# A change to a kernel

A Trainium2 kernel in Tile for eight cores. Each change is traced through the code before it is run; then its result is given, and at the end why.

## The inputs

From the reference program:

~~~python
kernel_name = 'mk_conv_seq_d2_conv_nchw256_8c8d96'
~~~

The reference program's inputs, by name, type and shape, before any split over the cores:

~~~text
x: bfloat16 [4, 256, 64, 64]
L0_conv_w1: bfloat16 [128, 256, 7, 7]
L0_conv_b1: bfloat16 [128]
L0_conv_w2: bfloat16 [49, 128, 1, 1]
L0_conv_b2: bfloat16 [49]
L1_conv_w1: bfloat16 [64, 256, 1, 1]
L1_conv_g1: bfloat16 [64]
L1_conv_b1: bfloat16 [64]
L1_conv_w2: bfloat16 [64, 64, 3, 3]
L1_conv_g2: bfloat16 [64]
L1_conv_b2: bfloat16 [64]
L1_conv_w3: bfloat16 [256, 64, 1, 1]
L1_conv_g3: bfloat16 [256]
L1_conv_b3: bfloat16 [256]
~~~

## The kernel

This version passes the check below.

~~~python
from contextlib import ExitStack
import ml_dtypes
import numpy as np
from concourse import bass, mybir
from concourse.kernels.custom_comms.operand import get_peer_info
from concourse.libnrt import ArmIdentity
BF = mybir.dt.bfloat16
F32 = mybir.dt.float32
ALU = mybir.AluOpType
ACT = mybir.ActivationFunctionType
ET = mybir.EngineType
AX = mybir.AxisListType
EPS = 1e-5
PAIRS = [((1, 1), (1, 2)), ((2, 1), (2, 2)), ((1, 3), (2, 3)), ((3, 1), (3, 2)), ((3, 3),)]
NT = {1: 4, 2: 4, 3: 3}
BOTH, TOP, BOT = 0, 1, 2
PHASE = {
    (0, 0): [(0, BOTH), (1, BOTH)],
    (0, 1): [(0, BOT), (1, BOT), (2, BOTH)],
    (1, 0): [(1, BOTH), (3, BOTH)],
    (1, 1): [(1, BOT), (2, BOT), (3, BOT), (4, BOTH)],
}
def input_shard_spec():
    return {"x": (("core_a", "core_b"), None, None, None)}
def _consts():
    bf = ml_dtypes.bfloat16
    ident = np.eye(128, dtype=np.float32)
    zsel = np.zeros((128, 8, 15, 32), np.float32)
    for u in range(7):
        for v in range(7):
            for s in range(8):
                for wi in range(32):
                    if (wi - s + 3) % 8 == v:
                        zsel[u * 7 + v, s, u + 4, wi] = 1
    mask = np.zeros((128, 2, 16), np.float32)
    for q in range(128):
        for fw in range(2):
            for wl in range(16):
                mask[q, fw, wl] = abs(q % 32 - (2 * wl + fw)) <= 3
    fold = np.zeros((128, 3, 49), np.float32)
    for k in range(49):
        fold[k, BOTH, k] = fold[64 + k, BOTH, k] = 1
        fold[k, TOP, k] = 1
        fold[64 + k, BOT, k] = 1
    cb = np.concatenate([ident, mask.reshape(128, 32), fold.reshape(128, 147)], 1).astype(bf)
    f2 = np.tile(np.eye(64, dtype=np.float32), (2, 2))
    selp = np.zeros((128, 3), np.float32)
    for r in range(8):
        selp[2 * r, 0], selp[2 * r, 1], selp[2 * r + 1, 2] = 1 / 16, -1 / 16, 1 / 16
    sel3 = np.zeros((128, 6), np.float32)
    for r in range(8):
        for m in range(2):
            n = 1 / 8 if m == 0 else 1 / 16384
            sel3[4 * r + 2 * m, 3 * m], sel3[4 * r + 2 * m, 3 * m + 1] = n, -n
            sel3[4 * r + 2 * m + 1, 3 * m + 2] = n
    cf = np.concatenate([ident, f2, selp, sel3], 1).astype(np.float32)
    hm = np.ones((2, 128, 2), np.float32)
    hm[0, 64:, 0] = 0
    hm[1, :64, 1] = 0
    return cb, cf, zsel[:49].reshape(49, -1).astype(bf), hm
def kernel(tc, ins, outs):
    nc = tc.nc
    out = outs[0]
    es = ExitStack()
    cb_np, cf_np, z_np, hm_np = _consts()
    cb_d = nc.inline_tensor(cb_np, name="cbf")
    cf_d = nc.inline_tensor(cf_np, name="cf32")
    z_d = nc.inline_tensor(z_np, name="zsel")
    hm_d = nc.inline_tensor(hm_np, name="hmask")
    by_logical = {ArmIdentity(k, n=128).logical: ArmIdentity(k, n=128) for k in range(128)}
    pid = nc.partition_id()
    half = pid % 2
    pp = es.enter_context(tc.sbuf_pool(name="persist", bufs=1))
    R = [pp.tile([128, 8, 512], BF, name=f"recv{k}") for k in range(8)]
    ev = [pp.tile([16 if i < 2 else 32, 128], F32, name=f"every{i}") for i in range(3)]
    EH = [pp.tile([128, 64], F32, name=f"eh{i}") for i in range(2)]
    cc = es.enter_context(
        tc.collective(
            replica_groups=[list(range(8))],
            shared_outs=[t[:] for t in (*R, *ev, *EH)],
            sems=12,
        )
    )
    sem_st, sem_halo, sem_r = cc.sems[0:3], cc.sems[3], cc.sems[4:12]
    cb = pp.tile([128, 128 + 32 + 147], BF, name="cb")
    cf = pp.tile([128, 256 + 9], F32, name="cf")
    zs = pp.tile([49, 8, 15, 32], BF, name="zs")
    hmask = pp.tile([128, 2], F32, name="hmask_t")
    ident = cb[:, 0:128]
    mask = cb[:, 128:160].rearrange("p (a b) -> p a b", a=2)
    fold = cb[:, 160:307].rearrange("p (a b) -> p a b", a=3)
    identf, foldf, selp, sel3 = cf[:, 0:128], cf[:, 128:256], cf[:, 256:259], cf[:, 259:265]
    xT = pp.tile([128, 4, 6, 256], BF, name="xT")
    w2T = pp.tile([128, 64], BF, name="w2T")
    w2Tp = pp.tile([128, 128], BF, name="w2Tp")
    bcol = pp.tile([128, 1], F32, name="bcol")
    w1cT = pp.tile([128, 2, 64], BF, name="w1cT")
    w3T = pp.tile([128, 256], BF, name="w3T")
    w3z = pp.tile([128, 2, 256], BF, name="w3z")
    WB = pp.tile([128, 2, 3, 128], BF, name="WB")
    gb = pp.tile([128, 8], F32, name="gb")
    wp = es.enter_context(tc.sbuf_pool(name="wpool", bufs=2))
    dp = es.enter_context(tc.sbuf_pool(name="dpool", bufs=1))
    ps = es.enter_context(tc.psum_pool(name="ps", bufs=1))
    psB = es.enter_context(tc.psum_pool(name="psB", bufs=3))
    def bank(name, dt=F32):
        return psB.tile([128, 512 if dt == F32 else 1024], dt, name=name, tag="b")
    acc = {}
    wz = pp.tile([128, 512], BF, name="wz")
    epst = pp.tile([128, 1], F32, name="epst")
    def warm(n):
        b = bank("warm")
        for _ in range(n):
            nc.tensor.matmul(b[:], wz[:, 0:128], wz[:], start=True, stop=True)
    early_cm = tc.sbuf_pool(name="early", bufs=1)
    ep = early_cm.__enter__()
    xr = ep.tile([128, 2, 44, 64], BF, name="xr")
    ras = [[dp.tile([128, 11, 2, 76], BF, name=f"ra{a}_{m}") for a in range(3)] for m in range(2)]
    xc = ep.tile([128, 4, 24, 32], BF, name="xc")
    ms = tc.manual_schedule(engines={ET.PE, ET.DVE, ET.Activation, ET.SP})
    ms.__enter__()
    for h in range(2):
        nc.vector.memset(xr[:, :, 38 * h : 38 * h + 6, :], 0.0)
    for t in ras[0] + ras[1]:
        nc.gpsimd.memset(t[:, :, :, 0:6], 0.0)
        nc.gpsimd.memset(t[:, :, :, 70:76], 0.0)
    for r in (0, 23):
        nc.gpsimd.memset(xc[:, :, r, :], 0.0)
    x = ins["x"]
    def load_x(m):
        nc.sync.dma_start(
            out=xr[:, m, bass.ds(6 - 6 * half, 38), :],
            in_=x[0, m * 128 : m * 128 + 128, bass.ds(half * 26, 38), :],
        )
    w1d = ins["L0_conv_w1"]
    w1t = [ep.tile([128, 128, 49], BF, name="w1raw", bufs=2) for _ in range(2)]
    def load_w1(m, c0, c1):
        nc.sync.dma_start(
            out=w1t[m][:, c0:c1].rearrange("o c t -> o (c t)"),
            in_=w1d[:, m * 128 + c0 : m * 128 + c1].rearrange("o c u v -> o (c u v)"),
        )
    w2raw = ep.tile([49, 128], BF, name="w2raw")
    b1c = ep.tile([128, 1], BF, name="b1c")
    b2c = ep.tile([128, 1], BF, name="b2c")
    nc.vector.memset(wz[:], 0.0)
    nc.vector.memset(epst[:], EPS)
    nc.vector.memset(w2T[:], 0.0)
    nc.vector.memset(w2Tp[:], 0.0)
    nc.vector.memset(b2c[:], 0.0)
    load_w1(0, 0, 64)
    nc.scalar.dma_start(out=cb[:], in_=cb_d[:, :])
    nc.scalar.dma_start(out=w2raw[:], in_=ins["L0_conv_w2"].rearrange("k o a b -> k (o a b)"))
    load_x(0)
    load_w1(0, 64, 128)
    load_x(1)
    load_w1(1, 0, 128)
    nc.sync.dma_start(out=b1c[:], in_=ins["L0_conv_b1"].rearrange("(o a) -> o a", a=1))
    nc.sync.dma_start(out=b2c[64:113, :], in_=ins["L0_conv_b2"].rearrange("(o a) -> o a", a=1))
    nc.sync.dma_start(out=zs[:].rearrange("p a b c -> p (a b c)"), in_=z_d[:, :])
    nc.sync.dma_start(out=cf[:], in_=cf_d[:, :])
    nc.sync.dma_start(out=hmask[:], in_=hm_d[bass.ds(half, 1), :, :].rearrange("a p c -> p (a c)"))
    w1c = ep.tile([64, 256], BF, name="w1c")
    nc.sync.dma_start(out=w1c[:], in_=ins["L1_conv_w1"].rearrange("o c a b -> o (c a b)"))
    w2c = ep.tile([64, 64, 9], BF, name="w2c")
    nc.sync.dma_start(
        out=w2c[:].rearrange("o i t -> o (i t)"), in_=ins["L1_conv_w2"].rearrange("o i a b -> o (i a b)")
    )
    w3c = ep.tile([128, 2, 64], BF, name="w3c")
    nc.sync.dma_start(out=w3c[:], in_=ins["L1_conv_w3"].rearrange("(m o) c a b -> o m (c a b)", m=2))
    gbr = ep.tile([128, 8], BF, name="gbr")
    for i, nm in enumerate(("g1", "b1", "g2", "b2")):
        for h in range(2):
            nc.sync.dma_start(
                out=gbr[h * 64 : h * 64 + 64, i : i + 1],
                in_=ins["L1_conv_" + nm].rearrange("(o a) -> o a", a=1),
            )
    for i, nm in enumerate(("g3", "b3")):
        nc.sync.dma_start(
            out=gbr[:, 4 + 2 * i : 6 + 2 * i], in_=ins["L1_conv_" + nm].rearrange("(m o) -> o m", m=2)
        )
    nc.gpsimd.memset(WB[:], 0.0)
    nc.gpsimd.memset(w3z[:], 0.0)
    dummy = ep.tile([128, 1], F32, name="dummy")
    nc.scalar.copy(dummy[:], epst[:])
    warm(9)
    pw = bank("pw2", BF)
    nc.tensor.transpose(pw[:, 0:49], w2raw[:, :], ident[0:49, 0:49])
    warm(12)
    nc.vector.tensor_copy(w2T[:, 0:49], pw[:, 0:49])
    nc.vector.tensor_copy(w2Tp[:, 64:113], pw[:, 0:49])
    def make_bias():
        pb = bank("pbias")
        nc.tensor.matmul(pb[:, 0:1], w2Tp[:], b1c[:], start=True, stop=True)
        nc.vector.tensor_tensor(bcol[:], pb[:, 0:1], b2c[:], ALU.add)
    W = {}
    G = {}
    def fuse(m, groups=range(7)):
        if groups[0] == 0:
            W[m] = wp.tile([128, 49, 64], BF, name="W")
            nc.gpsimd.memset(W[m][:, :, 49:64], 0.0)
        w = W[m]
        for t0 in (8 * g for g in groups):
            n = min(8, 49 - t0)
            if m == 0 and t0 >= 24:
                b = ps.tile([128, 512], F32, name="pfuse0", tag=f"acc{t0 // 8 - 2}")
            elif m == 1 and t0 % 16:
                b = ps.tile([128, 512], F32, name="pfuse1", tag=f"acc{3 + t0 // 16 % 2}")
            else:
                b = bank("pfuse")
            for t in range(n):
                nc.tensor.matmul(
                    b[:, t * 64 : t * 64 + 49], w1t[m][:, :, t0 + t], w2T[:, 0:49], start=True, stop=True
                )
            dst = w[:, t0 : t0 + n, 0:49]
            src = b[:, 0 : n * 64].rearrange("p (t k) -> p t k", k=64)[:, :, 0:49]
            if (t0 // 8) % 2:
                nc.vector.tensor_copy(dst, src)
            else:
                nc.scalar.copy(dst, src)
    def fuse_sums(m, part):
        w = W[m] if part == 0 else G[m][0]
        wv = w[:].rearrange("p (u v) k -> p u v k", u=7)
        if part == 0:
            g12 = wp.tile([128, 4, 3, 64], BF, name="G12")
            G[m] = (w, g12)
            for mu in range(4):
                nc.vector.tensor_tensor(g12[:, mu], wv[:, 2 * mu, 0:6:2], wv[:, 2 * mu, 1:6:2], ALU.add)
            W[m] = lambda a, b, mu, mv: (
                wv[:, 2 * mu, 2 * mv] if b == 1 else (wv[:, 2 * mu, 6] if mv == 3 else g12[:, mu, mv])
            )
            return
        g12 = G[m][1]
        wu2 = wp.tile([128, 3, 7, 64], BF, name="WU2")
        g32 = wp.tile([128, 3, 3, 64], BF, name="G32")
        g22 = wp.tile([128, 3, 3, 64], BF, name="G22")
        for mu in range(3):
            nc.vector.tensor_tensor(wu2[:, mu], wv[:, 2 * mu], wv[:, 2 * mu + 1], ALU.add)
        for mu in range(3):
            nc.vector.tensor_tensor(g22[:, mu], wu2[:, mu, 0:6:2], wu2[:, mu, 1:6:2], ALU.add)
        for mu in range(3):
            nc.vector.tensor_tensor(
                g32[:, mu], wv[:, 2 * mu + 1, 0:6:2], wv[:, 2 * mu + 1, 1:6:2], ALU.add
            )
        def g(a, b, mu, mv):
            if a == 2:
                if mu == 3:
                    return g(1, b, 3, mv)
                if b == 2:
                    return g22[:, mu, mv] if mv < 3 else wu2[:, mu, 6]
                return wu2[:, mu, 2 * mv + (b == 3)]
            u = 2 * mu + (a == 3)
            if b == 2:
                if mv == 3:
                    return wv[:, u, 6]
                return (g12 if a == 1 else g32)[:, mu, mv]
            return wv[:, u, 2 * mv + (b == 3)]
        W[m] = g
    D = {}
    def rows(m, a):
        xm = xr[:, m].rearrange("p (i f) w -> p i f w", f=4)
        t = ras[m][a - 1]
        if a == 1:
            nc.vector.tensor_tensor(t[:, :, :, 6:70], xm[:, :, 0:2, :], xm[:, :, 2:4, :], ALU.subtract)
        elif a == 2:
            nc.scalar.copy(t[:, :, :, 6:70], xm[:, :, 2:4, :])
        else:
            nc.vector.tensor_tensor(
                t[:, 0:10, :, 6:70], xm[:, 1:11, 0:2, :], xm[:, 0:10, 2:4, :], ALU.subtract
            )
    def cols(m, a, b):
        d = dp.tile([128, 11, 4, 19], BF, name=f"D{a}{b}" + (f"_{m}" if 3 in (a, b) else ""))
        n = 11 if a < 3 else 10
        src = ras[m][a - 1][:, 0:n].rearrange("p i h w -> p (i h) w").rearrange("p g (j f) -> p g f j", f=4)
        dst = d[:, 0:n].rearrange("p i (h w) j -> p (i h) w j", h=2)
        def tap(off, cnt=19):
            return src[:, :, off % 4 : off % 4 + 2, off // 4 : off // 4 + cnt]
        if b == 1:
            nc.vector.tensor_tensor(dst, tap(0), tap(2), ALU.subtract)
        else:
            nc.vector.tensor_tensor(dst[:, :, :, 0:18], tap(4, 18), tap(2, 18), ALU.subtract)
        D[m, a, b] = d
    def moving(m, a, b, mu, mv):
        if b != 2:
            return D[m, a, b][:, mu : mu + 8, :, mv : mv + 16]
        v = ras[m][a - 1][:].rearrange("p i h (j f) -> p (i h) f j", f=4)
        return v[:, 2 * mu : 2 * mu + 16, 2:4, mv : mv + 16]
    def compact(m):
        xm = xr[:, m].rearrange("p (r h) (w f) -> p r h f w", h=2, f=2)
        xcv = xc[:].rearrange("p (h f) r w -> p h f r w", h=2)
        for h in range(2):
            nc.gpsimd.tensor_copy(
                xcv[:, h, :, 1:23, :].rearrange("p f r w -> p r f w"), xm[:, :, h, :, :]
            )
    def make_xT(m, cs=range(4)):
        for c in cs:
            b = bank("pxT", BF)
            for k in range(6):
                nc.tensor.transpose(
                    b[:, k * 128 : k * 128 + 128],
                    xc[:, c, 4 * k : 4 * k + 4, :].rearrange("p r w -> p (r w)"),
                    ident,
                )
            dst = xT[:, c, :, m * 128 : m * 128 + 128]
            src = b[:, 0:768].rearrange("p (k c) -> p k c", k=6)
            if c % 2:
                nc.vector.tensor_copy(dst, src)
            else:
                nc.scalar.copy(dst, src)
    def accv(k, h, b):
        v = acc[k][h * 64 : h * 64 + 64, :]
        if b == 2:
            return v.rearrange("p (g f j) -> p g f j", f=2, j=16)
        return v.rearrange("p (i c j) -> p i c j", c=4, j=16)
    def conv(m, k, lo=0, hi=None):
        if k not in acc:
            acc[k] = ps.tile([128, 512], F32, name=f"acc{k}", tag=f"acc{k}")
        pr = PAIRS[k]
        if len(pr) == 2:
            a0, a1 = pr
            s0 = [(0, a0, mu, mv) for mu in range(NT[a0[0]]) for mv in range(NT[a0[1]])]
            s1 = [(1, a1, mu, mv) for mu in range(NT[a1[0]]) for mv in range(NT[a1[1]])]
            seq = []
            for i in range(max(len(s0), len(s1))):
                seq += s0[i : i + 1] + s1[i : i + 1]
        else:
            s = [(pr[0], mu, mv) for mu in range(3) for mv in range(3)]
            seq = [(i % 2, p, mu, mv) for i, (p, mu, mv) in enumerate(s)]
        last = {h: max(i for i, q in enumerate(seq) if q[0] == h) for h in range(2)}
        seen = set()
        for i, (h, (a, b), mu, mv) in enumerate(seq):
            if not lo <= i < (len(seq) if hi is None else hi):
                seen.add(h)
                continue
            nc.tensor.matmul(
                accv(k, h, b),
                W[m](a, b, mu, mv),
                moving(m, a, b, mu, mv),
                start=(m == 0 and h not in seen),
                stop=(m == 1 and i == last[h]),
            )
            seen.add(h)
    rows(0, 1)
    rows(0, 2)
    cols(0, 1, 1)
    fuse(0)
    fuse_sums(0, 0)
    cols(0, 2, 1)
    fuse_sums(0, 1)
    conv(0, 0)
    ms.__exit__(None, None, None)
    pe_only = es.enter_context(ExitStack())
    pe_only.enter_context(tc.manual_schedule(engines={ET.PE}))
    conv(0, 1)
    rows(1, 1)
    cols(1, 1, 1)
    rows(1, 2)
    cols(1, 2, 1)
    compact(0)
    for i in range(4):
        fuse(1, range(2 * i, min(7, 2 * i + 2)))
        make_xT(0, (i,))
    fuse_sums(1, 0)
    fuse_sums(1, 1)
    conv(1, 0)
    compact(1)
    make_bias()
    make_xT(1)
    cols(0, 1, 3)
    cols(0, 2, 3)
    rows(0, 3)
    rows(1, 3)
    nc.vector.tensor_copy(gb[:], gbr[:])
    pw1 = bank("pw1c", BF)
    for m in range(2):
        nc.tensor.transpose(pw1[:, m * 64 : m * 64 + 64], w1c[:, m * 128 : m * 128 + 128], ident[0:64, 0:64])
    nc.scalar.copy(w1cT[:].rearrange("p m o -> p (m o)"), pw1[:, 0:128])
    w2d = ep.tile([64, 9, 2, 64], BF, name="w2d")
    for h in range(2):
        nc.gpsimd.tensor_copy(w2d[:, :, h, :], w2c[:].rearrange("o i t -> o t i"))
    pw2 = bank("pw2c", BF)
    for t in range(9):
        nc.tensor.transpose(
            pw2[:, t * 64 : t * 64 + 64], w2d[:, t].rearrange("o h i -> o (h i)"), ident[0:64, 0:64]
        )
    tv = pw2[:, 0:576].rearrange("p (y x o) -> p y x o", y=3, x=3)
    nc.vector.tensor_copy(WB[0:64, 0, :, 0:64], tv[0:64, 1])
    nc.vector.tensor_copy(WB[0:64, 0, :, 64:128], tv[0:64, 0])
    nc.vector.tensor_copy(WB[0:64, 1, :, 64:128], tv[0:64, 2])
    nc.vector.tensor_copy(WB[64:128, 0, :, 0:64], tv[64:128, 0])
    nc.vector.tensor_copy(WB[64:128, 1, :, 0:64], tv[64:128, 2])
    nc.vector.tensor_copy(WB[64:128, 1, :, 64:128], tv[64:128, 1])
    w3d = ep.tile([128, 2, 2, 64], BF, name="w3d")
    for h in range(2):
        nc.gpsimd.tensor_copy(w3d[:, :, h, :], w3c[:])
    pw3 = bank("pw3c", BF)
    for m in range(2):
        nc.tensor.transpose(
            pw3[:, m * 128 : m * 128 + 128], w3d[:, m].rearrange("o h c -> o (h c)"), ident
        )
    nc.scalar.copy(w3T[:], pw3[:, 0:256])
    for h in range(2):
        nc.gpsimd.tensor_copy(w3z[64 * h : 64 * h + 64, h, :], w3T[64 * h : 64 * h + 64, :])
    early_cm.__exit__(None, None, None)
    lp = es.enter_context(tc.sbuf_pool(name="late", bufs=1, reuse_waits="tile"))
    A = [lp.tile([128, 3, 2, 4, 4, 32], BF, name=f"A{f}") for f in range(2)]
    Y = lp.tile([128, 2, 32, 64], BF, name="Y")
    S = lp.tile([128, 17, 66], BF, name="S")
    nc.gpsimd.memset(S[:, :, 0:1], 0.0)
    nc.gpsimd.memset(S[:, :, 65:66], 0.0)
    P = {}
    def evacP(k):
        p = lp.tile([128, 512], BF, name=f"P{k}")
        if k == 1:
            nc.scalar.activation(p[:], acc[k][:], ACT.Identity, bias=bcol[:])
        else:
            nc.scalar.copy(p[:], acc[k][:])
        P[k] = p
    AT = {}
    SM = {}
    def phaseL(fh, fw):
        L = bank("L")
        lst = PHASE[fh, fw]
        for t in range(4):
            for i, (k, f) in enumerate(lst):
                nc.tensor.matmul(
                    L[:, t * 49 : t * 49 + 49],
                    P[k][:, t * 128 : t * 128 + 128],
                    fold[:, f],
                    start=(t == 0 and i == 0),
                    stop=(i == len(lst) - 1),
                    skip_group_check=True,
                )
        Lv = L[:, 0:196].rearrange("p (t k) -> p t k", t=4)
        mx = lp.tile([128, 4], F32, name="mx", bufs=2)
        nc.vector.tensor_reduce(mx[:], Lv, axis=AX.X, op=ALU.max, negate=True)
        e = lp.tile([128, 4, 49], F32, name="e", bufs=2)
        sm = lp.tile([128, 4], F32, name="sm", bufs=2)
        for t in range(4):
            nc.scalar.activation(
                e[:, t], Lv[:, t], ACT.Exp, bias=mx[:, t : t + 1], accum_out=sm[:, t : t + 1]
            )
        SM[fh, fw] = (e, sm)
    def phaseN(fh, fw):
        e, sm = SM[fh, fw]
        nc.vector.reciprocal(sm[:], sm[:])
        at = lp.tile([128, 4, 49], BF, name="at", bufs=2)
        nc.vector.tensor_tensor(at[:], e[:], sm[:].unsqueeze(2).to_broadcast([128, 4, 49]), ALU.mult)
        AT[fh, fw] = at
    def phaseT(fh, fw):
        at = AT[fh, fw]
        pt = bank("pat", BF)
        for t in range(4):
            nc.tensor.transpose(pt[0:49, t * 128 : t * 128 + 128], at[:, t, :], ident)
        aT = lp.tile([49, 8, 4, 16], BF, name="aT", bufs=2)
        nc.scalar.copy(aT[:].rearrange("p a b c -> p (a b c)"), pt[0:49, 0:512])
        AT[fh, fw] = aT
    def phaseG(fh, fw, bs=(1, 0, 2)):
        aT = AT[fh, fw]
        for b in bs:
            rhs_ok = [rh for rh in range(2) if (2 * rh + fh, b) not in ((0, 2), (3, 0))]
            G = bank("G")
            Gv = G[:].rearrange("p (r t c j s) -> p r t c j s", r=2, t=4, c=4, j=4)
            av = aT[:].rearrange("p (t r) c (j s) -> p r t c s j", r=2, s=4)
            for rh in rhs_ok:
                r = 2 * rh + fh
                for s4 in range(4):
                    s = 2 * s4 + fw
                    ri = 4 * (b - 1) - r + 7
                    nc.tensor.matmul(
                        Gv[:, rh, :, :, :, s4],
                        zs[0:49, s, ri : ri + 4, :].rearrange("p a b -> p (a b)"),
                        av[:, rh, :, :, s4, :],
                        start=True,
                        stop=True,
                        skip_group_check=True,
                    )
            r0, r1 = rhs_ok[0], rhs_ok[-1] + 1
            n = (r1 - r0) * 16
            nc.vector.tensor_tensor(
                A[fh][:, b, r0:r1].rearrange("p r t c (w f) -> p f (r t c) w", f=2)[:, fw],
                G[:, r0 * 256 : r1 * 256].rearrange("p (g w) -> p g w", w=16),
                mask[:, fw].unsqueeze(1).to_broadcast([128, n, 16]),
                ALU.mult,
            )
    HX = ps.tile([128, 512], F32, name="HX", tag="acc0")
    HZ = ps.tile([128, 512], F32, name="HZ", tag="acc1")
    def conv1(dst, hp, row, i0, n, p0, first):
        for m in range(2):
            nc.tensor.matmul(
                dst[hp * 64 : hp * 64 + 64, p0 * 64 : (p0 + n) * 64],
                w1cT[:, m, :],
                Y[:, m].rearrange("p (i f) w -> p i f w", f=4)[:, i0 : i0 + n, row, :],
                start=(m == 0 and first),
                stop=(m == 1),
                skip_group_check=True,
            )
    def involute(fh, parts=((0, 0, 0), (1, 0, 1), (0, 1, 0), (1, 1, 1))):
        for m, tp, on_act in parts:
            if True:
                b = bank("py")
                bv = b[:].rearrange("p (t r h w f) -> p t h f r w", t=2, r=2, h=2, f=2)
                first = True
                for db in (1, 0, 2):
                    for t2 in range(2):
                        t = tp * 2 + t2
                        for c in range(4):
                            rs = slice(0, 2)
                            if (fh, db) == (0, 2):
                                rs = slice(1, 2)
                            if (fh, db) == (1, 0):
                                rs = slice(0, 1)
                            nc.tensor.matmul(
                                bv[:, t2, c // 2, c % 2, rs, :],
                                xT[:, c, t + db, m * 128 : m * 128 + 128],
                                A[fh][:, db, rs, t, c, :],
                                start=first,
                                stop=(db == 2),
                                skip_group_check=True,
                            )
                            first = False
                dst = Y[:, m].rearrange("p (g f) w -> p g (f w)", f=4)[
                    :, 4 * tp : 4 * tp + 4, 128 * fh : 128 * fh + 128
                ]
                src = b[:].rearrange("p (g w) -> p g w", g=4)
                if not on_act:
                    nc.vector.tensor_copy(dst, src)
                else:
                    nc.scalar.copy(dst, src)
    evacP(0)
    conv(1, 1)
    evacP(1)
    conv(0, 2, 0, 10)
    cols(1, 1, 3)
    cols(1, 2, 3)
    phaseL(0, 0)
    phaseN(0, 0)
    cols(0, 3, 1)
    cols(0, 3, 3)
    cols(1, 3, 1)
    cols(1, 3, 3)
    conv(0, 2, 10)
    conv(1, 2, 0, 6)
    phaseT(0, 0)
    conv(1, 2, 6, 12)
    phaseG(0, 0, (1, 0))
    conv(1, 2, 12, 18)
    phaseG(0, 0, (2,))
    conv(1, 2, 18)
    evacP(2)
    conv(0, 3, 0, 8)
    phaseL(0, 1)
    phaseN(0, 1)
    conv(0, 3, 8)
    phaseT(0, 1)
    conv(1, 3, 0, 8)
    phaseG(0, 1, (1, 0))
    conv(1, 3, 8, 16)
    phaseG(0, 1, (2,))
    conv(1, 3, 16)
    mt = es.enter_context(ExitStack())
    pe_only.close()
    mt.enter_context(tc.manual_schedule(engines={ET.PE, ET.DVE, ET.Activation}))
    evacP(3)
    conv(0, 4, 0, 5)
    phaseL(1, 0)
    conv(0, 4, 5)
    phaseN(1, 0)
    conv(1, 4)
    evacP(4)
    involute(0, ((0, 0, 1),))
    phaseT(1, 0)
    phaseL(1, 1)
    involute(0, ((1, 0, 0),))
    phaseG(1, 0, (1,))
    phaseN(1, 1)
    phaseG(1, 0, (0,))
    involute(0, ((0, 1, 1),))
    phaseT(1, 1)
    phaseG(1, 0, (2,))
    warm(1)
    phaseG(1, 1, (1, 0))
    involute(0, ((1, 1, 1),))
    phaseG(1, 1, (2,))
    conv1(HZ, 0, 0, 0, 8, 0, True)
    conv1(HX, 1, 1, 0, 8, 0, True)
    involute(1, ((0, 0, 0), (1, 0, 1)))
    conv1(HX, 0, 2, 0, 4, 0, True)
    conv1(HZ, 1, 3, 0, 4, 1, True)
    involute(1, ((0, 1, 0), (1, 1, 1)))
    conv1(HZ, 1, 3, 4, 3, 5, False)
    conv1(HZ, 1, 3, 7, 1, 0, False)
    conv1(HX, 0, 2, 4, 4, 4, False)
    mt.close()
    pe_only.enter_context(tc.manual_schedule(engines={ET.PE}))
    def small(n, cols, name):
        return lp.tile([n, cols], F32, name=name)
    def stats_exchange(i, st, ncol, fold_m):
        pr = bank(f"prow{i}")
        nc.tensor.matmul(pr[0:ncol, 0:128], st[:, 0:ncol], fold_m, start=True, stop=True)
        row = small(ncol, 128, f"row{i}")
        nc.vector.tensor_copy(row[:], pr[0:ncol, 0:128])
        inc = cc.remote_dma_broadcast_einops(
            ev[i][:], row[:], remote_sem=sem_st[i], repeat="R s f -> S (R s) f"
        )
        return inc
    def bn_local(i, tiles):
        bs = lp.tile([128, len(tiles), 6], F32, name=f"bs{i}")
        for j, t in enumerate(tiles):
            nc.vector.bn_stats(bs[:, j], t)
        return bn_finish(i, bs)
    def bn_finish(i, bs):
        st = small(128, 2, f"st{i}")
        nc.vector.bn_aggr(st[:], bs[:].rearrange("p a b -> p (a b)"))
        nc.vector.scalar_tensor_tensor(st[:, 1:2], st[:, 0:1], st[:, 0:1], st[:, 1:2], ALU.mult, ALU.add)
        return st
    def bn_affine(i):
        pg = bank(f"pg{i}")
        nc.tensor.matmul(pg[:, 0:3], ev[i][:], selp[0:16, :], start=True, stop=True)
        v = small(128, 1, f"v{i}")
        sc = small(128, 1, f"sc{i}")
        bi = small(128, 1, f"bi{i}")
        nc.vector.tensor_scalar(v[:], pg[:, 1:2], pg[:, 0:1], pg[:, 2:3], ALU.mult, ALU.add)
        nc.scalar.activation(v[:], v[:], ACT.Abs_reciprocal_sqrt, bias=epst[:])
        nc.vector.tensor_tensor(sc[:], v[:], gb[:, 2 * i : 2 * i + 1], ALU.mult)
        nc.vector.tensor_scalar(bi[:], pg[:, 1:2], sc[:], gb[:, 2 * i + 1 : 2 * i + 2], ALU.mult, ALU.add)
        return sc, bi
    edge = small(128, 64, "edge")
    nc.scalar.copy(edge[:], HZ[:, 0:64])
    for arm in tc.SwitchCoreId([ET.Pool], n=128):
        peer = by_logical[arm.logical ^ 1]
        info = get_peer_info(arm.pa, peer.pa)
        for n in range(2):
            hp = slice(64 * n, 64 * n + 64)
            cc.remote_dma(
                EH[1 - n][hp],
                edge[hp],
                remote_sem=sem_halo,
                pid=info.peer_pid,
                routing_id=info.peer_routing_id,
                dma_engine_mask=info.peer_dma_mask,
            )
    for n in range(2):
        hp = slice(64 * n, 64 * n + 64)
        nc.gpsimd.tensor_copy(EH[n][hp], edge[hp])
    st = bn_local(0, [HZ[:], HX[:]])
    warm(6)
    inc0 = stats_exchange(0, st, 2, foldf)
    warm(5)
    cc.wait_inc(sem_st[0], inc0, acquire=[ev[0][:]])
    cc.wait_inc(sem_halo, 32, acquire=[e[:] for e in EH])
    sc, bi = bn_affine(0)
    warm(4)
    xv = HX[:].rearrange("p (i w) -> p i w", i=8)
    zv = HZ[:].rearrange("p (i w) -> p i w", i=8)
    def aff(dst, src, on):
        nc.vector.tensor_scalar(dst, src, sc[on], bi[on], ALU.mult, ALU.add)
        nc.vector.tensor_scalar(dst, dst, 0.0, None, ALU.max)
    every = slice(0, 128)
    scm = small(128, 2, "scm")
    nc.gpsimd.tensor_tensor(scm[:, 0:1], sc[:], hmask[:, 1:2], ALU.mult)
    nc.gpsimd.tensor_tensor(scm[:, 1:2], bi[:], hmask[:, 1:2], ALU.mult)
    nc.scalar.activation(S[:, 1:8:2, 1:65], xv[:, 0:4], ACT.Relu, bias=bi[:], scale=sc[:])
    aff(S[:, 2:9:2, 1:65], zv[:, 1:5], every)
    nc.vector.tensor_scalar(S[:, 0, 1:65], EH[0][:], sc[:], bi[:], ALU.mult, ALU.add)
    nc.vector.tensor_scalar(S[:, 0, 1:65], S[:, 0, 1:65], 0.0, hmask[:, 0:1], ALU.max, ALU.mult)
    nc.scalar.activation(S[:, 9:16:2, 1:65], xv[:, 4:8], ACT.Relu, bias=bi[:], scale=sc[:])
    aff(S[:, 10:15:2, 1:65], zv[:, 5:8], every)
    nc.scalar.activation(S[:, 16, 1:65], EH[1][:], ACT.Relu, bias=scm[:, 1:2], scale=scm[:, 0:1])
    C2 = []
    for n, (j0, nj) in enumerate(((0, 8), (8, 4), (12, 4))):
        c2 = ps.tile([128, 512], F32, name=f"C2_{n}", tag=f"acc{2 + n}")
        for i in range(6):
            bl, dx = i // 3, i % 3
            nc.tensor.matmul(
                c2[:, 0 : nj * 64],
                WB[:, bl, dx, :],
                S[:, j0 + bl : j0 + bl + nj, dx : dx + 64],
                start=(i == 0),
                stop=(i == 5),
            )
        C2.append(c2[:, 0 : nj * 64])
    warm(4)
    bs1 = lp.tile([128, 4, 6], F32, name="bs1")
    for j, t in enumerate((C2[0][:, 0:256], C2[0][:, 256:512], C2[1], C2[2])):
        nc.vector.bn_stats(bs1[:, j], t)
    st = small(128, 2, "st1")
    nc.vector.bn_aggr(st[:], bs1[:].rearrange("p a b -> p (a b)"))
    nc.vector.scalar_tensor_tensor(st[:, 1:2], st[:, 0:1], st[:, 0:1], st[:, 1:2], ALU.mult, ALU.add)
    inc1 = stats_exchange(1, st, 2, foldf)
    warm(5)
    cc.wait_inc(sem_st[1], inc1, acquire=[ev[1][:]])
    sc, bi = bn_affine(1)
    warm(6)
    H2 = []
    hs = small(128, 4, "hs")
    for q in range(4):
        h2 = lp.tile([128, 256], BF, name=f"H2_{q}")
        src = C2[0][:, 256 * q : 256 * q + 256] if q < 2 else C2[q - 1]
        if q >= 2:
            tmp = lp.tile([128, 256], F32, name="h2tmp", bufs=2)
            nc.vector.tensor_scalar(tmp[:], src, sc[:], bi[:], ALU.mult, ALU.add)
            nc.vector.tensor_scalar(h2[:], tmp[:], 0.0, 0.0, ALU.max, ALU.add, accum_out=hs[:, q : q + 1])
        else:
            nc.scalar.activation(h2[:], src, ACT.Relu, bias=bi[:], scale=sc[:], accum_out=hs[:, q : q + 1])
        H2.append(h2)
    cnt = [0]
    slots = [("acc0", ps), ("acc1", ps), ("b", psB), ("b", psB), ("b", psB), ("acc2", ps), ("acc3", ps), ("acc4", ps)]
    def conv3(m, q, tag=None):
        tg, pool = slots[cnt[0] % 8]
        cnt[0] += 1
        t = pool.tile([128, 512], F32, name="c3", tag=tg)
        for par in range(2):
            nc.tensor.matmul(
                t[:].rearrange("p (j r w) -> p r j w", r=2, w=64)[:, par],
                w3z[:, par, m * 128 : m * 128 + 128],
                H2[q][:],
                start=(par == 0),
                stop=True,
                skip_group_check=True,
            )
        return t
    bs3 = lp.tile([128, 4, 6], F32, name="bs3")
    sq3 = small(128, 4, "sq3")
    st3 = small(128, 4, "st3")
    hst = small(128, 1, "hst")
    hsb = lp.tile([128, 2], BF, name="hsb")
    nc.vector.tensor_reduce(hst[:], hs[:], axis=AX.X, op=ALU.add)
    nc.vector.tensor_copy(hsb[:, 0:1], hst[:])
    nc.vector.tensor_tensor(hsb[:, 1:2], hst[:], hsb[:, 0:1], ALU.subtract)
    for n, q in enumerate((0, 2, 1, 3)):
        t = conv3(0, q)
        nc.vector.bn_stats(bs3[:, q], t[:])
        t = conv3(1, q)
        junk = lp.tile([128, 512], BF, name="junk", bufs=2)
        nc.scalar.activation(junk[:], t[:], ACT.Square, accum_out=sq3[:, q : q + 1])
    pm = bank("pm")
    for i in range(2):
        nc.tensor.matmul(pm[:, 0:1], w3T[:, 128:256], hsb[:, i : i + 1], start=(i == 0), stop=(i == 1))
    warm(3)
    nc.vector.tensor_copy(st3[:, 2:3], pm[:, 0:1])
    nc.vector.bn_aggr(st3[:, 0:2], bs3[:].rearrange("p a b -> p (a b)"))
    nc.vector.scalar_tensor_tensor(
        st3[:, 1:2], st3[:, 0:1], st3[:, 0:1], st3[:, 1:2], ALU.mult, ALU.add
    )
    nc.vector.tensor_reduce(st3[:, 3:4], sq3[:], axis=AX.X, op=ALU.add)
    inc2 = stats_exchange(2, st3, 4, identf)
    warm(4)
    cc.wait_inc(sem_st[2], inc2, acquire=[ev[2][:]])
    pg = bank("pg3")
    nc.tensor.matmul(pg[:, 0:6], ev[2][:], sel3[0:32, :], start=True, stop=True)
    sc3 = small(128, 2, "sc3")
    bi3 = small(128, 2, "bi3")
    v3 = small(128, 2, "v3")
    for m in range(2):
        c = slice(m, m + 1)
        g = [pg[:, 3 * m + i : 3 * m + i + 1] for i in range(3)]
        nc.vector.tensor_scalar(v3[:, c], g[1], g[0], g[2], ALU.mult, ALU.add)
        nc.scalar.activation(v3[:, c], v3[:, c], ACT.Abs_reciprocal_sqrt, bias=epst[:])
        nc.vector.tensor_tensor(sc3[:, c], v3[:, c], gb[:, 4 + m : 5 + m], ALU.mult)
        nc.vector.tensor_scalar(bi3[:, c], g[1], sc3[:, c], gb[:, 6 + m : 7 + m], ALU.mult, ALU.add)
    F = [lp.tile([128, 512], BF, name=f"F{k}") for k in range(8)]
    for k in range(8):
        m, q = k // 4, k % 4
        t = conv3(m, q)
        tmp = lp.tile([128, 512], F32, name="ftmp", bufs=3)
        nc.vector.scalar_tensor_tensor(
            tmp[:],
            t[:],
            sc3[:, m : m + 1],
            Y[:, m, 8 * q : 8 * q + 8, :].rearrange("p h w -> p (h w)"),
            ALU.mult,
            ALU.add,
        )
        nc.scalar.activation(F[k][:], tmp[:], ACT.Relu, bias=bi3[:, m : m + 1])
    def dst(r, k):
        m, q = k // 4, k % 4
        h = 32 * (r % 2) + 8 * q
        return out[r // 2, 128 * m : 128 * m + 128, h : h + 8, :].rearrange("c h w -> c (h w)")
    for arm in tc.SwitchCoreId([ET.Pool, ET.SP, ET.Activation], n=128):
        r = arm.logical % 8
        if r == 0:
            for k in range(5):
                nc.sync.dma_start(out=dst(0, k), in_=F[k][:])
            for k in range(5, 8):
                nc.scalar.dma_start(out=dst(0, k), in_=F[k][:])
            n = sum(
                bin(get_peer_info(by_logical[arm.logical + i].pa, arm.pa).peer_dma_mask).count("1")
                for i in range(1, 8)
            )
            for k in range(8):
                cc.wait_inc(sem_r[k], n, acquire=[R[k][:]])
                for i in range(1, 8):
                    eng = nc.sync if k == 0 or (7 * k + i) % 2 else nc.scalar
                    eng.dma_start(out=dst(i, k), in_=R[k][:, i, :])
        else:
            peer = by_logical[arm.logical - r]
            info = get_peer_info(arm.pa, peer.pa)
            for k in range(8):
                cc.remote_dma(
                    R[k][:, r, :],
                    F[k][:],
                    remote_sem=sem_r[k],
                    pid=info.peer_pid,
                    routing_id=info.peer_routing_id,
                    dma_engine_mask=info.peer_dma_mask,
                )
    es.close()
~~~

## The check

Each version is built for the chip and then run in the instruction-level simulator with its race detector on. The run must end, and the outputs must be finite and agree with the reference within bounds. A version can fail by a data race, a semaphore race, a deadlock, NaN or inf, wrong values, a read of memory that it has not written, or a refusal by the build. The simulator fills memory that was never written with NaN and refuses most reads of bytes that still belong to an earlier tile. Tile gives a tile its slot at its first write; tiles of one tag take their slots in the order in which the code first writes them, while other ready work may be reordered; a deadlock over slots is found when the kernel is built.

## Change 1, to the kernel above

~~~diff
--- before.py
+++ after.py
@@ -96,6 +96,8 @@
     bcol = pp.tile([128, 1], F32, name="bcol")
     w1cT = pp.tile([128, 2, 64], BF, name="w1cT")
     w3T = pp.tile([128, 256], BF, name="w3T")
+    w3d = pp.tile([128, 2, 2, 64], BF, name="w3d")
+    dgG = pp.tile([128, 2, 128], BF, name="dgG")
     w3z = pp.tile([128, 2, 256], BF, name="w3z")
     WB = pp.tile([128, 2, 3, 128], BF, name="WB")
     gb = pp.tile([128, 8], F32, name="gb")
@@ -389,7 +391,6 @@
     nc.vector.tensor_copy(WB[64:128, 0, :, 0:64], tv[64:128, 0])
     nc.vector.tensor_copy(WB[64:128, 1, :, 0:64], tv[64:128, 2])
     nc.vector.tensor_copy(WB[64:128, 1, :, 64:128], tv[64:128, 1])
-    w3d = ep.tile([128, 2, 2, 64], BF, name="w3d")
     for h in range(2):
         nc.gpsimd.tensor_copy(w3d[:, :, h, :], w3c[:])
     pw3 = bank("pw3c", BF)
@@ -400,6 +401,8 @@
     nc.scalar.copy(w3T[:], pw3[:, 0:256])
     for h in range(2):
         nc.gpsimd.tensor_copy(w3z[64 * h : 64 * h + 64, h, :], w3T[64 * h : 64 * h + 64, :])
+    for m in range(2):
+        nc.gpsimd.tensor_scalar(dgG[:, m], ident, gb[:, 4 + m : 5 + m], None, ALU.mult)
     early_cm.__exit__(None, None, None)
     lp = es.enter_context(tc.sbuf_pool(name="late", bufs=1, reuse_waits="tile"))
     A = [lp.tile([128, 3, 2, 4, 4, 32], BF, name=f"A{f}") for f in range(2)]
@@ -736,42 +739,83 @@
     pm = bank("pm")
     for i in range(2):
         nc.tensor.matmul(pm[:, 0:1], w3T[:, 128:256], hsb[:, i : i + 1], start=(i == 0), stop=(i == 1))
-    warm(3)
+    warm(2)
     nc.vector.tensor_copy(st3[:, 2:3], pm[:, 0:1])
     nc.vector.bn_aggr(st3[:, 0:2], bs3[:].rearrange("p a b -> p (a b)"))
     nc.vector.scalar_tensor_tensor(
         st3[:, 1:2], st3[:, 0:1], st3[:, 0:1], st3[:, 1:2], ALU.mult, ALU.add
     )
     nc.vector.tensor_reduce(st3[:, 3:4], sq3[:], axis=AX.X, op=ALU.add)
+    FT = {}
+    def preload(k):
+        m, q = k // 4, k % 4
+        FT[k] = (
+            ps.tile([128, 512], F32, name=f"FT{k}", tag=f"acc{k}")
+            if k < 5
+            else psB.tile([128, 512], F32, name=f"FT{k}", tag="b")
+        )
+        nc.tensor.matmul(
+            FT[k][:],
+            ident,
+            Y[:, m, 8 * q : 8 * q + 8, :].rearrange("p h w -> p (h w)"),
+            start=True,
+            stop=False,
+            skip_group_check=True,
+        )
+    preload(0)
+    preload(1)
     inc2 = stats_exchange(2, st3, 4, identf)
-    warm(4)
+    for k in range(2, 5):
+        preload(k)
+    warm(5)
     cc.wait_inc(sem_st[2], inc2, acquire=[ev[2][:]])
     pg = bank("pg3")
     nc.tensor.matmul(pg[:, 0:6], ev[2][:], sel3[0:32, :], start=True, stop=True)
     sc3 = small(128, 2, "sc3")
     bi3 = small(128, 2, "bi3")
     v3 = small(128, 2, "v3")
+    dg = lp.tile([128, 2, 128], BF, name="dg")
+    w3s = lp.tile([128, 2, 128], BF, name="w3s")
+    pw3s = bank("pw3s")
     for m in range(2):
         c = slice(m, m + 1)
         g = [pg[:, 3 * m + i : 3 * m + i + 1] for i in range(3)]
         nc.vector.tensor_scalar(v3[:, c], g[1], g[0], g[2], ALU.mult, ALU.add)
         nc.scalar.activation(v3[:, c], v3[:, c], ACT.Abs_reciprocal_sqrt, bias=epst[:])
+        nc.vector.tensor_scalar(dg[:, m], dgG[:, m], v3[:, c], None, ALU.mult)
+        nc.tensor.matmul(
+            pw3s[:, m * 128 : m * 128 + 128],
+            w3d[:, m].rearrange("o h c -> o (h c)"),
+            dg[:, m],
+            start=True,
+            stop=True,
+            skip_group_check=True,
+        )
+    for m in range(2):
+        c = slice(m, m + 1)
+        nc.vector.tensor_copy(w3s[:, m], pw3s[:, m * 128 : m * 128 + 128])
         nc.vector.tensor_tensor(sc3[:, c], v3[:, c], gb[:, 4 + m : 5 + m], ALU.mult)
-        nc.vector.tensor_scalar(bi3[:, c], g[1], sc3[:, c], gb[:, 6 + m : 7 + m], ALU.mult, ALU.add)
+        nc.vector.tensor_scalar(
+            bi3[:, c], pg[:, 3 * m + 1 : 3 * m + 2], sc3[:, c], gb[:, 6 + m : 7 + m], ALU.mult, ALU.add
+        )
     F = [lp.tile([128, 512], BF, name=f"F{k}") for k in range(8)]
     for k in range(8):
         m, q = k // 4, k % 4
-        t = conv3(m, q)
-        tmp = lp.tile([128, 512], F32, name="ftmp", bufs=3)
-        nc.vector.scalar_tensor_tensor(
-            tmp[:],
-            t[:],
-            sc3[:, m : m + 1],
-            Y[:, m, 8 * q : 8 * q + 8, :].rearrange("p h w -> p (h w)"),
-            ALU.mult,
-            ALU.add,
-        )
-        nc.scalar.activation(F[k][:], tmp[:], ACT.Relu, bias=bi3[:, m : m + 1])
+        if k > 4:
+            preload(k)
+        for par in range(2):
+            nc.tensor.matmul(
+                FT[k][:].rearrange("p (j r w) -> p r j w", r=2, w=64)[:, par],
+                w3s[64 * par : 64 * par + 64, m],
+                H2[q][64 * par : 64 * par + 64, :],
+                start=False,
+                stop=True,
+                skip_group_check=True,
+            )
+        if k % 2:
+            nc.vector.tensor_scalar(F[k][:], FT[k][:], bi3[:, m : m + 1], 0.0, ALU.add, ALU.max)
+        else:
+            nc.scalar.activation(F[k][:], FT[k][:], ACT.Relu, bias=bi3[:, m : m + 1])
     def dst(r, k):
         m, q = k // 4, k % 4
         h = 32 * (r % 2) + 8 * q
~~~

### Trace

1. The hunks in order.
- `w3d` moves from the early pool to persist. `dgG` is new there, [128,2,128] BF. The old `ep.tile` line for `w3d` goes.
- Pool writes `dgG[:, m]` from `ident` and `gb[:, 4+m]`.
- `warm(3)` becomes `warm(2)`. `preload(k)` puts `Y` into tags `acc0..acc4` (k<5) or `b` (k>4). Preloads 0–1 come before `stats_exchange`, 2–4 after it. `warm(4)` becomes `warm(5)`.
- `dg`, `w3s` (SBUF) and `pw3s` (tag `b`) are new.
- The final loop drops `conv3`, `ftmp` and the `scalar_tensor_tensor`. It adds two matmuls per k into `FT[k]` with K=64 slices, then evacuates on DVE (odd k) or ACT (even k).

2. Space: is there still room? Persist grows by 2·512 = 1024 bytes and early shrinks by 512. With 32-byte padding, persist without the new tiles is about 94144, wpool 25600, dpool 37120 and early 47104, which sums to 203968; the 1024 makes it 204992. About 208 KiB is 212992, so about 8000 bytes remain. In the late pool three `ftmp` buffers (6144 bytes) go, and `dg` and `w3s` add 1024. No growth there.

3. `w3d` and `dgG`: who writes before the reads? `nc.gpsimd.tensor_copy(w3d[:, :, h, :], w3c[:])` runs for h=0 and 1 and covers all 256 columns. `dgG[:, m]` is written for m=0 and 1, from `ident` (loaded in `cb`) and `gb`, which `nc.vector.tensor_copy(gb[:], gbr[:])` filled in full. Every operand is in SBUF, so the Pool engine's lack of a PSUM port is not touched. Both tiles outlive `early_cm.__exit__`, because they are in `pp`.

4. Slots: can the preloads deadlock? The eight statistics `conv3` calls use acc0, acc1, b, b, b, acc2, acc3, acc4. `preload(0)` needs acc0 free of the `bn_stats` of (0,q=0), and `preload(1)` needs acc1 free of the `Square` of (1,q=0). Neither reader depends on later PE work. Preloads 2–4 need the readers of (1,q=1), (0,q=3) and (1,q=3), which are also earlier. The same holds for `C2` on acc2–acc4, whose readers produced `H2`.

5. Tag `b` with three slots near the end: the last `warm`, then `pg3`, `pw3s`, FT5, FT6, FT7. FT5 takes the warm slot, and FT6 and FT7 those of `pg3` and `pw3s`. `pg3` is last read by the `bi3` lines and `pw3s` by the `w3s` copies, all before the loop and needing no FT tile. No cycle appears.

6. Accumulation flags: does `start=False` meet set bits? `preload` writes all 512 columns over 128 partitions with `start=True`, so it clears the bank's bits and sets them all. Both later matmuls add onto Y. `warm(5)`, `pg3` and `pw3s` are in other banks. In `pw3s` the m=1 matmul with `start=True` clears bits, not data, and nothing accumulates onto the m=0 columns.

7. Arithmetic: `pw3s[hc, o]` is the sum over o' of `w3d[o', hc]·dg[o', o]`, with `dg = diag(g·v)`. Hence `w3s[hc, o]` = w3[o,c]·g·v, which is the old `sc3` folded in. FT is then Y + sc·conv, and the evacuation adds `bi3` and clips at 0, which is the old formula. `ident` times Y is exact, and rounding `dg` and `w3s` to bf16 costs about 2^-9 relative each. The `bi3` lines spell out g[1] for each m, so the leftover `g` of the last trip is not misused.

8. The final matmuls, by operand. For k=0: m=0, q=0. With par=0 the stationary is `w3s[0:64, 0]` ([64,128]) and the moving operand `H2[0][0:64]`; the output is columns 0–63, 128–191, … of the acc0 bank on 128 partitions. With par=1 both operands start at partition 64, and the output is the interleaved other columns of the same bank on the same 128 partitions. The value is right: `S`/`H2` hold the two row parities on the two partition halves, as `w3z` encoded with zeros.

9. Is the pair ordered? The row position in the array comes from where the operands start in SBUF, so par=0 is the row tile at 0 and par=1 the row tile at 64. The Trainium skill's PSUM page says that different row tiles may not access one PSUM bank at the same time, that nothing in hardware restricts it, and that writes from two row tiles of one tiling mode into one bank × quadrant raise a collision. Here both write all four quadrants of one bank. The tensor engine page says matmuls on distinct row groups run concurrently, starting about 4 ns apart. That they start and end in program order does not separate their writes.

10. Does a line close it? Tile leaves two TensorE instructions on one bank in queue order only, and names exactly two row tiles into one bank as the case that this does not cover. Between par=0 and par=1 there is no semaphore, other engine or intervening matmul. The removed form used `w3z[:, par, ...]`, all 128 rows padded with zeros, so both its matmuls spanned the full array. The printed kernel's other short contractions (`zs[0:49]`, `ident[0:64, 0:64]`, `selp[0:16]`, `sel3[0:32]`) all start at partition 0.

11. Middle and last trips: k=4 (m=1, q=0, acc4) has the same pair. At k=7, `preload(7)` is a full-array matmul, followed by the same unordered pair in a `b` bank. All eight trips repeat the conflict, on every core.

12. The evacuations: odd k on DVE reads PSUM with the `bi3` pointer and writes bf16 to SBUF, and ACT does the even k. Each reads one FT bank after its matmuls, and Tile serialises the two engines on that bank. `dst` and the sends read `F[k]` as before.

13. Weighing: space, slots, bits, values and first writes all close. What stays open is the par=0/par=1 pair, two row tiles writing one bank and the same quadrants unordered, first at k=0 and on every schedule. A PSUM bank conflict is the forecast; the remaining doubt is whether the race detector models overlap between row tiles.

Verdict before the run: it fails with a data race (chance of passing: 33 in 100).

### Result

The version failed with a data race.

~~~text
concourse.bass_interp.WorkerRaceCondition: Worker process crashed during simulation: 1 (exit code 1), 2 (exit code 1), 3 (exit code 1), 4 (exit code 1), 5 (exit code 1), 6 (exit code 1), 7 (exit code 1), 8 (exit code 1)
Worker 1 raised bass_rust.PsumBankConflict: PSUM bank conflict (core 0): PE WRITE(FT0_1715) and the earlier PE WRITE(FT0_1715) both use PSUM bank 4, partitions 0-31, and nothing orders them: the earlier instruction is PE instruction #1710 and engine PE is only synchronized with PE instructions through #1708. PSUM collision: two Tensor Engine matmuls from different row tiles (stationary operands at SBUF partitions 0 and 64, tiling mode 64x128) write the same PSUM bank quadrant (partitions 0-127 and 0-127) without ordering. The PE array runs different row tiles of one tiling mode concurrently; o [cut]
Prior Instruction I-1767 :  PE Matmult out=[dt.float32@FT0_1715_set:[[512, 128], [128, 4], [1, 64]]] in=[dt.bfloat16@H2_0_1649_set:[[256, 64], [1, 256]], dt.bfloat16@w3s_1743_set:[[256, 64], [1, 128]]] start_tensor_calc=False stop_tensor_calc=True tile_size=(64, 128) tile_position=(0, 0) ldweights=False  layer=timed_kernel
Current Instruction I-1768 :  PE Matmult out=[dt.float32@FT0_1715_set+64:[[512, 128], [128, 4], [1, 64]]] in=[dt.bfloat16@H2_0_1649_set+16384:[[256, 64], [1, 256]], dt.bfloat16@w3s_1743_set+16384:[[256, 64], [1, 128]]] start_tensor_calc=False stop_tensor_calc=True tile_size=(64, 128) tile_position=(64, 0) ldweights=False  update:S[PE_88]+=2 layer=timed_kernel
Prior Instruction Traceback:
File "kernel.py", line 807, in kernel
nc.tensor.matmul(
~~~

## Trying a fix

Steps 8 to 10 found it: prior I-1767 at tile_position (0, 0) and current I-1768 at (64, 0) are par=0 and par=1 of k=0, both writing FT0_1715 in bank 4. Zero-padded full-height stationaries, as in `w3z`, remove the row tiles in all eight trips.

~~~diff
--- before.py
+++ after.py
@@ -776,5 +776,6 @@
     v3 = small(128, 2, "v3")
     dg = lp.tile([128, 2, 128], BF, name="dg")
-    w3s = lp.tile([128, 2, 128], BF, name="w3s")
+    w3s = lp.tile([128, 2, 2, 128], BF, name="w3s")
+    nc.gpsimd.memset(w3s[:], 0.0)
     pw3s = bank("pw3s")
     for m in range(2):
@@ -794,5 +795,7 @@
     for m in range(2):
         c = slice(m, m + 1)
-        nc.vector.tensor_copy(w3s[:, m], pw3s[:, m * 128 : m * 128 + 128])
+        for par in range(2):
+            hp = slice(64 * par, 64 * par + 64)
+            nc.vector.tensor_copy(w3s[hp, m, par], pw3s[hp, m * 128 : m * 128 + 128])
         nc.vector.tensor_tensor(sc3[:, c], v3[:, c], gb[:, 4 + m : 5 + m], ALU.mult)
         nc.vector.tensor_scalar(
@@ -807,6 +810,6 @@
             nc.tensor.matmul(
                 FT[k][:].rearrange("p (j r w) -> p r j w", r=2, w=64)[:, par],
-                w3s[64 * par : 64 * par + 64, m],
-                H2[q][64 * par : 64 * par + 64, :],
+                w3s[:, m, par],
+                H2[q][:],
                 start=False,
                 stop=True,
~~~

Both matmuls of each trip now contract over 128 partitions, so queue order suffices. The memset fills every byte, and the four copies set the diagonal halves, leaving zeros against the other parity of `H2`. `w3s` grows by 512 bytes per partition, well under the 6144 that `ftmp` freed. PSUM slots stay unchanged. What remains is the doubt that the first fault hid a later one, such as the bf16 rounding of the folded weights. Chance of passing: 90 in 100.

The patched version passed the check.

The run confirms that full-height operands remove the fault, and no later fault showed in the simulator; the patched version was not run on a chip. The patch cures it. The change's preloads and folded scale stay; its 64-row slices go, and with them the overlap of the two parities in the array. A separate bank for each parity would also part them, but it needs twice the banks and `Y` loaded by parity.

## Why change 1 failed

The rule is on the Trainium skill's PSUM page: different row tiles of one tiling mode may not write one bank × quadrant unordered. Tile leaves two TensorE writes in queue order, which does not part row tiles. Before change 1 the final loop's `conv3` was protected by `w3z[:, par, ...]`, whose zeros let both matmuls span all 128 rows.

A chip would be harmed: that page reports error 1004 for such a pair at 4 or more fp32 columns, and each matmul here writes 256.

The trace in hindsight. The forecast was right. Steps 8 to 10 decided it. The list in step 10 is incomplete: it leaves out the transpose of `w2raw` with `ident[0:49, 0:49]`, a short contraction that also starts at partition 0. Recounted: persist 94144, wpool 25600, dpool 37120, early 47104, together 203968; 204992 with the new tiles, leaving 8000. The `conv3` slot order in step 4 and the three `b` slots in step 5 also hold.

Step 13's doubt, whether the detector models row tiles, is settled: it names them. The failing version was built and simulated, so space and slot deadlock are settled for it. Its report stops at `FT0`, so step 11's later conflicts rest on the code; the patched version ran all eight trips in full-height form. Its pass also bears out step 7: the bf16 rounding of the folded weights stays within the bounds.

To carry over. When a change replaces a zero-padded 128-row matmul by 64-row slices starting at partitions 0 and 64, check whether the matmuls write the same PSUM bank and quadrants; queue order on TensorE does not order different row tiles.
